# A change to a kernel

A Trainium2 kernel in raw Bass. Each change is traced through the code before it is run; then its result is given, and at the end why.

## The inputs

From the reference program:

~~~python
kernel_name = 'mk_xattn_ffn_d2_seqx_r8_12bbb5'
~~~

The reference program's inputs, by name, type and shape:

~~~text
x: float32 [4, 512, 128]
ctx_1024: float32 [4, 32, 128]
L0_xattn_ln_m_g: float32 [128]
L0_xattn_ln_m_b: float32 [128]
L0_xattn_ln_l_g: float32 [128]
L0_xattn_ln_l_b: float32 [128]
L0_xattn_Wq: float32 [128, 1024]
L0_xattn_Wkv: float32 [128, 2048]
L0_xattn_Wout: float32 [1024, 128]
L0_ffn_router_w: float32 [128, 8]
L0_ffn_router_b: float32 [8]
L0_ffn_w1: float32 [8, 128, 1024]
L0_ffn_w2: float32 [8, 512, 128]
L1_xattn_w_q: float32 [128, 128]
L1_xattn_w_kv: float32 [128, 16]
L1_xattn_w_concat: float32 [128, 128]
L1_ffn_Wr: float32 [128, 8]
L1_ffn_Wg: float32 [8, 128, 256]
L1_ffn_Wu: float32 [8, 128, 256]
L1_ffn_Wd: float32 [8, 256, 128]
~~~

## The kernel

This version passes the check below. Parts that the changes do not touch are left out, as marked.

~~~python
from contextlib import ExitStack
import concourse.bass as bass
from concourse import mybir
F32 = mybir.dt.float32
F32R = mybir.dt.float32r
I32 = mybir.dt.int32
U32 = mybir.dt.uint32
ALU = mybir.AluOpType
ACT = mybir.ActivationFunctionType
AX = mybir.AxisListType
P = 128
BANK = 512
EPS = 1e-5
class Steps:
    def __init__(self, sem, names):
        self.sem, self.names = sem, names
    def at(self, run, name):
        return self.sem, run * len(self.names) + self.names.index(name) + 1
# ... lines 19 to 28 left out
def build(nc, x, ctx, lnm_g, lnm_b, lnl_g, lnl_b, Wq, Wkv, Wout, rw, rb, w1, w2, cq, ckv, cc, Wr, Wg, Wu, Wd, out):
    B, S, D = x.shape
    M = ctx.shape[1]
# ... lines 32 to 34 left out
    E = rw.shape[1]
    F_B = w2.shape[1]
    F_D = Wd.shape[1]
    HC = 16
    DC = D // HC
    TPB = S // P
    NT = B * TPB
# ... lines 42 to 44 left out
    N = B * S
    ROW = D + 2
    TILES_B = (N - E) // P + E
    TILES_D = (2 * N - E) // P + E
    KNOWN = [(B - 1, B), (2, 3, B)]
# ... lines 50 to 57 stand in the diff
    with ExitStack() as stack:
        def sb(name, *shape, dt=F32):
            return stack.enter_context(nc.sbuf_tensor(name, [P, *shape], dt))
        def sem(name):
            return stack.enter_context(nc.semaphore(name))
        X = sb("X", NT, D)
        NRM = sb("NRM", TPB, ROW)
        WC = sb("WC", 4, D)
# ... lines 66 to 72 left out
        IDENT = sb("IDENT", P)
# ... lines 74 to 96 left out
        PSUMS = sb("PSUMS", 2, 2, S)
# ... lines 98 to 104 left out
        RW = sb("RW", 2, E)
        RB = sb("RB", E)
        RBT = RB[:, :].unsqueeze(1).broadcast_to([P, TPB, E])
# ... lines 108 to 121 stand in the diff
        ROW_OF = sb("ROW_OF", TILES_D, dt=I32)
        DONE = sb("DONE", E)
# ... lines 124 to 131 stand in the diff
            def sb1(name, *shape):
                return first.enter_context(nc.sbuf_tensor(name, [P, *shape], F32R))
            WH = sb1("WH", 3, INNER)
# ... lines 135 to 139 left out
            KH = sb1("KH", 2, S)
            KL = sb1("KL", 2, S)
# ... lines 142 to 155 stand in the diff
        C_BUFS = PTC[:, :, :, :].rearrange("p a b n -> p (a b n)")
        KBD = C_BUFS[:, 0:B * P].rearrange("p (b h k) -> p b h k", b=B, h=4)
        TOPC = C_BUFS[:, BANK:2 * BANK].rearrange("p (t c n) -> p t c n", t=TPB, c=4)
        TOPROWC = C_BUFS[:, 2 * BANK:3 * BANK]
        MINUSC = C_BUFS[:, 3 * BANK:3 * BANK + P]
        VBD = C_BUFS[:, 3 * BANK + P:3 * BANK + P + B * 32].rearrange("p (b n) -> p b n", b=B)
        SUMBD = C_BUFS[:, 3 * BANK + P + B * 32:3 * BANK + P + (B + 1) * 32]
        PSUM = stack.enter_context(nc.psum_tensor("PSUM", [P, 8, BANK], F32))
# ... lines 164 to 166 left out
        INTS = [PSUMS[:, 0, i, 0:E * NT].bitcast(I32) for i in range(2)]
        TOKEN_INTS = PSUMS[:, 0, 0, E * NT:E * NT + NT].bitcast(I32)
        NORMS = [BIG[:, 2, i * TPB * ROW:(i + 1) * TPB * ROW] for i in range(2 * B - 1)]
        NORM = [NORMS[b].rearrange("p (t n) -> p t n", t=TPB) for b in range(B)]
        NORM2 = [NORMS[B + b].rearrange("p (t n) -> p t n", t=TPB) for b in range(B - 1)] + [NRM[:, :, :]]
        FEAT = [OT[:, b, :] for b in range(B)]
        QT = [NORMS[b][:, 0:S] for b in range(B)]
        OC = PSUMS[:, :, 0, :]
# ... lines 175 to 181 stand in the diff
        ld_ctx, ld_g, ld_wq, ld_wk, ld_wv, ld_wout, ld_r, ld_c = (
            sem(f"ld_{n}") for n in ("ctx", "g", "wq", "wk", "wv", "wout", "r", "c"))
        s_gt, s_gk = sem("gains_turned"), sem("gains_kept")
        ld_w1, ld_w2, ld_d1, ld_d2 = (sem(f"ld_{n}") for n in ("w1", "w2", "d1", "d2"))
        cleared = [sem("cleared_b"), sem("cleared_d")]
        s_sent = [[sem(f"rows_{w}{i}") for i in "01"] for w in "bd"]
        s_x = [sem(f"list_tile_{i}") for i in range(8)]
# ... lines 189 to 196 stand in the diff
        runs = ["ctx", ("a", 0)]
        for b in range(B):
            runs += [("a", b + 1)] * (b + 1 < B) + [("r0", b - 1)] * (b > 0)
        runs += [("r0", B - 1)]
        RUN_OF = {name: i for i, name in enumerate(runs)}
        LN = Steps(sem("ln"), ["stats", "aggr"])
        LNP = Steps(sem("ln_pool"), ["eps", "less", "rstd", "bias"])
        s_nrm = sem("normed")
        LNB = [Steps(sem(f"ln_{b}"), ["stats", "aggr"]) for b in range(B)]
        LNBP = [Steps(sem(f"ln_pool_{b}"), ["eps", "less", "rstd", "bias"]) for b in range(B)]
# ... lines 207 to 211 left out
        TURN_OF = {name: i + 1 for i, name in enumerate(turns)}
        s_tr = sem("lane_turned")
        CTD = Steps(sem("ctx_dve"), ["ct", "low", "raw"])
        s_cth = sem("ctx_high")
        XTD = Steps(sem("features_dve"), ["feat", "low"])
# ... lines 217 to 236 left out
        RD0 = Steps(sem("route_b_dve"), R0)
        RP0 = Steps(sem("route_b_pe"), ["logits", "count"])
        s_re0 = sem("route_b_exp")
        RD1 = [Steps(sem(f"route_d_dve{b}"), R1) for b in range(B)]
        RP1 = [Steps(sem(f"route_d_pe{b}"), ["turn", "logits", "count"]) for b in range(B)]
        RA1 = [Steps(sem(f"route_d_act{b}"), ["xf", "exp"]) for b in range(B)]
        s_copied = sem("row_copies")
        TABLES = Steps(sem("tables"), ["has", "used", "mul", "shift", "incl", "incl2", "passed", "moved", "row", "row_of",
                                       "exp", "w_of"])
# ... lines 246 to 253 stand in the diff
        CMASKS = Steps(sem("masks"), ["one", "from", "head", "topc", "minus0", "minus1", "minus2", "minus3", "minus4"])
        CD = Steps(sem("kv_dve"), ["wk", "ctrep", "krep", "vrep", "mask4"])
        CP = Steps(sem("kv_pe"), ["k", "v"])
        s_kb, s_vb = sem("kb"), sem("vb")
        s_taken = [sem("taken_b"), sem("taken_d")]
        CPP = [Steps(sem(f"c_pe{b}"), ["turn", "q", "top", "topturn", "scores", "sums", "pv", "made"]) for b in range(B)]
        CPA = [Steps(sem(f"c_act{b}"), ["feat", "q", "toprow", "exp0", "exp1"]) for b in range(B)]
        CPD = [Steps(sem(f"c_dve{b}"), ["top0", "top1", "rec", "normed"]) for b in range(B)]
        s_cadd = sem("c_added")
        TAKES_BANKS = {"values", "context_values", "qk", "top", "max_turn", "scores", "context_scores", "context_sums", "spread", "out", "a_turn", "r0_turn", "r0_logits", "r0_run"}
        ITERATION = (
            "E A B PC CA0 C CA1 O0 ADD CS V qk p0 p1 t0 s0 t1 p2 t2 D s1 t3 p3 t4 P0 P2 s2 s3 rows mt O1 OUT "
# ... lines 266 to 269 left out
        for g in range(2 * B):
            put(GROUP * g + GROUP - 1, "CS", "context_scores", g)
            for half in range(2 if g < 2 * B - 1 else 0):
                put(GROUP * (g + 1) + 1, "PC", "context_sums", (g, half))
                put(GROUP * (g + 1) + 1, f"CA{half}", "context_add", (g, half))
# ... lines 275 to 325 left out
        last = 2 * B - 1
        for at in ITERATION:
# ... lines 328 to 374 left out
        def stage(which):
            FF, tiles = (F_B, TILES_B) if which == 0 else (F_D, TILES_D)
            return FF, tiles, 0 if which == 0 else TILES_B
# ... lines 378 to 384 left out
        def tile_banks(which, j):
            if which == 0:
                return (3 if j == 1 else 7, (2, 0)[j % 2], (6, 5)[j % 2]) if j < EARLY[0] else (6 + j % 2, (2, 0)[j % 2], 4 + j % 2)
            return (6, 5)[j % 2] if j < 4 else (7, 5)[j % 2], j % 3, (6, 4)[j % 2]
        def fetched(g):
            return s_x[g % 8], 16 * (g // 8 + 1)
        def scattered(g):
            return s_y[g % 8], 16 * (g // 8 + 1)
        def sync_program(sp):
# ... lines 394 to 396 left out
            for i, v in enumerate((lnl_g, lnl_b, lnm_g, lnm_b)):
# ... lines 398 to 403 left out
            sp.dma_start(RW[:, 0, :], rw).then_inc(ld_r, 16)
            sp.dma_start(RW[:, 1, :], Wr).then_inc(ld_r, 16)
# ... lines 406 to 412 stand in the diff
                    sp.dma_start(view[:, a:z, :], EMPTY[:, :].unsqueeze(1).broadcast_to([P, z - a, ROW])).then_inc(cleared[which], 16)
            sp.wait_ge(*CTD.at(0, "raw"))
            sp.wait_ge(s_vctx, 1)
# ... lines 416 to 421 stand in the diff
            sp.wait_ge(s_vp, B * KT)
            for c in range(F_B // P):
# ... lines 424 to 432 left out
            for which in range(2):
                FF, n_tiles, before = stage(which)
                for j in range(n_tiles):
                    if j in FIRST[which]:
                        sp.wait_ge(*table_made(which, j, "row_of"))
# ... lines 438 to 447 stand in the diff
                sp.wait_ge(s_vb, B + 1)
                if which == 1:
                    sp.wait_ge(*CPP[B - 1].at(0, "pv"))
                for k in range(which + 1):
                    for b in range(B):
                        sp.dma_start(PT[:, 2 * k, b, :].rearrange("p (t n) -> p t n", t=TPB),
                                     RES[which][k * N + b * S:k * N + (b + 1) * S, :].rearrange("(p t) n -> p t n", p=P)
                                     ).then_inc(s_back[k][b], 16)
                if which == 0:
                    sp.wait_ge(s_dn, TILES_B)
                    for i, w in enumerate((Wg, Wu)):
# ... lines 459 to 467 left out
        def pool_program(pool):
            pool.memset(IDENT[:, :], 0.0).then_inc(CONST.sem, 1)
            pool.wait_ge(*CONST.at(0, "ident0"))
            pool.affine_select(out=IDENT[:, :], in_=IDENT[:, :], compare_op=ALU.not_equal, fill=1.0, base=0,
                               pattern=[[-1, P]], channel_multiplier=1).then_inc(CONST.sem, 1)
# ... lines 473 to 480 stand in the diff
                pool.memset(MINUS_F, 0.0).then_inc(CONST.sem, 1)
                pool.memset(ROWS_F[:, :, :], 1.0).then_inc(CONST.sem, 1)
                pool.memset(SPREAD_F, 0.0).then_inc(CONST.sem, 1)
                for k in range(2):
                    pool.wait_ge(*CONST.at(0, f"minus{k}"))
                    pool.affine_select(out=MINUS_F, in_=MINUS_F, compare_op=ALU.not_equal, fill=-1.0, base=-64 * k,
                                       pattern=[[0, P]], channel_multiplier=1).then_inc(CONST.sem, 1)
                pool.wait_ge(*CONST.at(0, "rows0"))
                pool.memset(ROWS_F[:, 0:GROUP, 0:GROUP], 0.0).then_inc(CONST.sem, 1)
                pool.wait_ge(*CONST.at(0, "rows1"))
# ... lines 491 to 494 left out
                pool.wait_ge(*CONST.at(0, "rows_c0"))
                pool.affine_select(out=ROWS_F[:, GROUP, 0:GROUP], in_=ROWS_F[:, GROUP, 0:GROUP], compare_op=ALU.is_ge, fill=0.0,
                                   base=0, pattern=[[-M, GROUP]], channel_multiplier=1).then_inc(CONST.sem, 1)
# ... lines 498 to 504 stand in the diff
                    pool.wait_ge(*CONST.at(0, f"spread{k}"))
                    for p in range(GROUP):
                        for half in range(2):
                            part = SPREAD_F[:, p, 64 * half:64 * half + 64]
                            last = pool.affine_select(out=part, in_=part, compare_op=ALU.not_equal, fill=1.0,
                                                      base=-(64 * k + 32 * half + p), pattern=[[0, 64]], channel_multiplier=1)
                    last.then_inc(CONST.sem, 1)
                for i in range(E):
                    last = pool.memset(TIE[:, :, i:i + 1], float(E - i))
                last.then_inc(CONST.sem, 1)
                pool.wait_ge(*CONST.at(0, "ones"))
                pool.affine_select(out=LOWER[:, :], in_=ONES[:, :], compare_op=ALU.is_gt, fill=0.0, base=0, pattern=[[1, P]],
                                   channel_multiplier=-1).then_inc(CONST.sem, 1)
                pool.memset(INCL[:, :, :], 1.0).then_inc(CONST.sem, 1)
                pool.wait_ge(*CONST.at(0, "incl0"))
                pool.affine_select(out=INCL[:, :, :], in_=INCL[:, :, :], compare_op=ALU.is_ge, fill=0.0, base=0,
                                   pattern=[[1, E], [-1, E]], channel_multiplier=0).then_inc(CONST.sem, 1)
                for which in range(2):
                    for i in range(E):
                        last = pool.memset(RUN[:, which, 0, i:i + 1], float(i * N))
                last.then_inc(CONST.sem, 1)
                pool.memset(NEXT[:, E - 1:E], float(N)).then_inc(CONST.sem, 1)
            def scale_and_bias(lane, made, normed, run, j, n, twice=False):
# ... lines 528 to 530 left out
                if twice:
                    pool.tensor_scalar(RSTD[:, j, 0:n], MV[:, j, 0:n, 1], 1.0 + EPS, EPS * EPS, ALU.mult, ALU.add).then_inc(made.sem, 1)
                else:
                    pool.tensor_scalar(RSTD[:, j, 0:n], MV[:, j, 0:n, 1], EPS, None, ALU.add).then_inc(made.sem, 1)
                pool.tensor_scalar(NMR[:, j, 0:n], MV[:, j, 0:n, 0], -1.0, None, ALU.mult).then_inc(made.sem, 1)
# ... lines 536 to 538 left out
                pool.tensor_tensor(NMR[:, j, 0:n], NMR[:, j, 0:n], RSTD[:, j, 0:n], ALU.mult).then_inc(made.sem, 1)
            def send(which, b, rows, parts):
                for k, t in parts:
                    pool.indirect_dma_start(
                        LIST[which], bass.IndirectOffsetOnAxis(ap=SLOT[:, b % 2, k, t:t + 1].bitcast(U32), axis=0),
# ... lines 544 to 554 stand in the diff
            for name, a, place, banks in order_a:
                if name == "a_rstd":
                    scale_and_bias(LN, LNP, s_nrm, RUN_OF["a", a], 0, TPB, twice=True)
# ... lines 558 to 564 stand in the diff
                    i, kt = a
                    pool.wait_ge(s_exp, SCORED[name, a])
                    if i == 0:
# ... lines 568 to 572 left out
                    pool.tensor_tensor(PSUMS[:, i % 2], PTT[:, i % 2, 0] if kt == 1 else PSUMS[:, i % 2], PTT[:, i % 2, kt],
                                       ALU.add).then_inc(s_ps, 1)
                elif name == "masks":
                    pool.wait_ge(s_sc, len(scored))
                    pool.memset(CMASK[:, :], 1.0).then_inc(CMASKS.sem, 1)
                    pool.wait_ge(*CMASKS.at(0, "one"))
                    pool.affine_select(out=CMASK[:, :], in_=CMASK[:, :], compare_op=ALU.is_ge, fill=0.0, base=0,
                                       pattern=[[-DC, HC]], channel_multiplier=1).then_inc(CMASKS.sem, 1)
                    pool.wait_ge(*CMASKS.at(0, "from"))
                    pool.affine_select(out=CMASK[:, :], in_=CMASK[:, :], compare_op=ALU.is_ge, fill=0.0, base=DC - 1,
                                       pattern=[[DC, HC]], channel_multiplier=-1).then_inc(CMASKS.sem, 1)
# ... lines 584 to 587 left out
                    for c in range(4):
                        pool.wait_ge(*CMASKS.at(0, f"minus{c}"))
                        pool.affine_select(out=MINUSC.rearrange("p (h k) -> p h k", h=4), in_=MINUSC.rearrange("p (h k) -> p h k", h=4),
                                           compare_op=ALU.not_equal, fill=-1.0, base=-32 * c, pattern=[[-1, 4], [0, M]],
                                           channel_multiplier=1).then_inc(CMASKS.sem, 1)
                    pool.tensor_copy(SUMBD.rearrange("p (h d) -> p h d", h=4),
                                     ROWS_F[:, GROUP, 0:4].unsqueeze(2).broadcast_to([P, 4, DC])).then_inc(s_vb, 1)
                elif name == "kv_spread":
                    pool.wait_ge(*CD.at(0, "mask4"))
                    for b in range(B):
                        pool.tensor_tensor(KBD[:, b, :, :], CMASK4[:, :].unsqueeze(2).broadcast_to([P, 4, M]),
                                           KREP[:, b * M:(b + 1) * M].unsqueeze(1).broadcast_to([P, 4, M]), ALU.mult).then_inc(s_kb, 1)
                        pool.tensor_tensor(VBD[:, b, :].rearrange("p (h d) -> p h d", h=4),
                                           ROWS_F[:, GROUP, 0:4].unsqueeze(2).broadcast_to([P, 4, DC]),
                                           VREP[:, b, :].unsqueeze(1).broadcast_to([P, 4, DC]), ALU.mult).then_inc(s_vb, 1)
                elif name == "ev":
                    scatter(0, a)
            for j in range(EARLY[0], TILES_B):
                scatter(0, j)
            for name, a in order_c:
                if name == "c_scale":
                    scale_and_bias(LNB[a], LNBP[a], s_nrmb[a], 0, a, TPB)
# ... lines 610 to 616 stand in the diff
                elif name == "r_back":
                    send(1, a, [NORM[a], NORM2[a]], [(1, t) for t in range(TPB)])
            for j in range(TILES_D):
                scatter(1, j)
        def scalar_program(act):
# ... lines 622 to 628 left out
            def nrm(t):
                return NRM[:, t, 0:D]
            normalise(RUN_OF["ctx"], 1, lambda t: CTX, lambda t: CTXN, 1)
            def round_weights(w, ld):
                act.wait_ge(ld, 16)
                act.activation(WH[:, w, :], WA[:, w * INNER:(w + 1) * INNER], ACT.Copy).then_inc(s_wh, 1)
            def round_context_keys(part):
                act.wait_ge(s_kc, part + 1)
                act.activation(KCH[:, part * GROUP:(part + 1) * GROUP, :].rearrange("p n m -> p (n m)"), PSUM[:, 7 - part, :],
                               ACT.Copy).then_inc(s_kch, 1)
            def keep_weights(which, j):
                FF, n_tiles, before = stage(which)
                g = before + j
                if j in FIRST[which]:
                    act.wait_ge(*table_made(which, j, "w_of"))
                if j == 0:
                    act.wait_ge(*((ld_w1, 48) if which == 0 else (ld_d1, 32)))
# ... lines 646 to 659 stand in the diff
                if which == 0:
                    keep_weights(which, first)
                    keep_weights(which, first + 1)
                for j in range(first, n_tiles):
                    silu(which, j)
                    if j + 2 < n_tiles:
# ... lines 666 to 668 left out
            act.activation(CTH[:, :], CT, ACT.Copy).then_inc(s_cth, 1)
            round_weights(0, ld_wq)
            normalise(RUN_OF["a", 0], 0, x_of(0), nrm, TPB)
            def split_features(b):
# ... lines 673 to 677 left out
                act.activation(XTH[:, k, :], XT[:, :], ACT.Copy).then_inc(s_xth, 1)
# ... lines 679 to 681 left out
            act.wait_ge(*CONST.at(0, "minus2"))
            act.activation(MINUS[:, :], MINUS_F, ACT.Copy).then_inc(s_const_r, 1)
            for name, a, place, banks in order_a:
                if name == "values":
# ... lines 686 to 689 left out
                    act.activation(V[:, b % 2, kt, :].rearrange("p (a n) -> p a n", a=2), PSUM[:, place:place + 2, :],
                                   ACT.Copy).then_inc(s_v, 1)
                elif name == "context_values":
                    act.wait_ge(s_vctx, 1)
                    act.activation(VC[:, :, :, :].rearrange("p (a b) g n -> p a (b g n)", a=2), PSUM[:, place:place + 2, :],
                                   ACT.Copy).then_inc(s_vc, 1)
                elif name == "context_keys":
                    round_context_keys(a)
                elif name == "spread_rounded":
                    act.wait_ge(*CONST.at(0, "spread"))
                    act.activation(SPREAD[:, :, :], SPREAD_F, ACT.Copy).then_inc(s_const_r, 1)
                elif name == "qk":
# ... lines 702 to 704 left out
                    act.activation(QH[:, a % 2, :], PSUM[:, place, :], ACT.Copy).then_inc(s_qkh, 1)
                    act.activation(KH[:, a % 2, :], PSUM[:, place + 1, :], ACT.Copy).then_inc(s_qkh, 1)
                    if a >= GROUP:
                        act.wait_ge(s_sc, context_of(a // GROUP - 1))
                    act.activation(QF[:, a % GROUP, :], PSUM[:, place, :], ACT.Copy).then_inc(s_qkh, 1)
                elif name == "max_turn":
# ... lines 711 to 713 left out
                    act.activation(TOPROW[:, a % GROUP, :], PSUM[:, place, :], ACT.Copy).then_inc(s_toprow, 1)
# ... lines 715 to 731 left out
                elif name == "pv" and a[1] == KT - 1:
# ... lines 733 to 736 left out
                    act.activation(OT[:, i % OTS, :], PSUM[:, 6, :], ACT.Copy).then_inc(s_ot, 1)
                elif name == "one_over" and a[1] == 0:
# ... lines 739 to 742 left out
                    act.activation(REC[0:64, :], PSUM[0:64, 7, :], ACT.Copy).then_inc(s_half, 1)
                elif name == "one_over" and a[1] == 3:
# ... lines 745 to 748 left out
                    act.activation(RECS[0:64, :], REC[0:64, :], ACT.Copy).then_inc(s_rech, 1)
# ... lines 750 to 769 left out
            for name, a in order_c:
                if name == "c_norm":
                    normalise(0, a, x_of(a), lambda t: NORM[a][:, t, 0:D], TPB, LNBP[a], s_nrmb[a])
                elif name == "c_feat":
                    act.wait_ge(*CPP[a].at(0, "turn"))
                    act.activation(FEAT[a], PSUM[:, 6, :], ACT.Copy).then_inc(CPA[a].sem, 1)
                elif name == "c_q":
                    act.wait_ge(*CPP[a].at(0, "q"))
                    act.activation(QT[a], PSUM[:, 6, :], ACT.Copy).then_inc(CPA[a].sem, 1)
                elif name == "c_topturn":
# ... lines 780 to 782 left out
                    act.activation(TOPROWC, PSUM[:, 6, :], ACT.Copy).then_inc(CPA[a].sem, 1)
# ... lines 784 to 790 left out
                elif name == "r_norm":
                    normalise(1, a, x_of(a), lambda t: NORM[a][:, t, 0:D], TPB, LNBP[a], s_nrmb[a])
                elif name == "r_turn":
                    act.wait_ge(*RP1[a].at(0, "turn"))
                    act.activation(FEAT[a], PSUM[:, 7, :], ACT.Copy).then_inc(RA1[a].sem, 1)
# ... lines 796 to 803 stand in the diff
                elif name == "ew":
                    keep_weights(1, a)
# ... lines 806 to 808 left out
        def vector_program(dve):
            def x_of(b):
                return lambda t: X[:, b * TPB + t, :]
            def features(b, bank):
# ... lines 813 to 819 left out
                dve.tensor_scalar(XT[:, :], PSUM[:, bank, :], GAINS[:, 0:1], GAINS[:, 1:2], ALU.mult, ALU.add).then_inc(XTD.sem, 1)
# ... lines 821 to 850 left out
            dve.tensor_scalar(CT, PSUM[:, 7, 0:P], GAINS[:, 2:3], GAINS[:, 3:4], ALU.mult, ALU.add).then_inc(CTD.sem, 1)
# ... lines 852 to 862 left out
            def first_largest(steps, run, names, vals, top, hot, tmp, tmp2, part):
# ... lines 864 to 867 left out
                else:
                    dve.wait_ge(*steps.at(run, names[1]))
                    dve.wait_ge(*CONST.at(0, "tie"))
                    dve.tensor_tensor(tmp, tmp, TIE[:, :, :], ALU.mult).then_inc(steps.sem, 1)
# ... lines 872 to 875 left out
            def route(which, step, b, steps, run, rows, bank):
# ... lines 877 to 882 left out
                def tell(i):
                    i.then_inc(steps.sem, 1)
# ... lines 885 to 906 left out
                elif step == "run":
# ... lines 908 to 910 left out
                    else:
# ... lines 912 to 914 left out
                        dve.wait_ge(s_copied, b + 1)
# ... lines 916 to 920 left out
                    for t in range(TPB):
# ... lines 922 to 926 left out
                        tell(dve.tensor_tensor(RUN[:, which, at + 1, :], RUN[:, which, at, :],
                                               PSUM[:, bank, (TPB + t) * E:(TPB + t + 1) * E], ALU.add))
                    after("run3")
                    tell(dve.tensor_tensor(place, RUN[:, which, b * TPB:(b + 1) * TPB, :], by_tile, ALU.add))
                elif step == "slot":
# ... lines 932 to 935 left out
                    tell(dve.tensor_tensor(share, ROUT[:, b % 2, 2:2 + n], place.unsqueeze(1).broadcast_to([P, n, TPB, E]), ALU.mult))
                    after("share")
                    tell(dve.tensor_reduce(place_f, share, AX.X, ALU.add))
                    after("slotf")
                    tell(dve.tensor_copy(SLOT[:, b % 2, 0:n, :], place_f))
                    if which == 0:
                        dve.wait_ge(s_re0, b + 1)
                        tell(dve.tensor_reduce(sm, ex, AX.X, ALU.add))
# ... lines 944 to 952 stand in the diff
                dve.wait_ge(*made)
                if before:
                    dve.wait_ge(*before)
                dve.tensor_tensor(xb, xb, PSUM[:, bank, :].rearrange("p (t n) -> p t n", t=TPB), ALU.add).then_inc(added, 1)
            def tables(which, level, part):
# ... lines 958 to 960 left out
                end = FIRST[which][level + 1] if early else stage(which)[1]
# ... lines 962 to 969 left out
                def tell(i):
                    i.then_inc(steps.sem, 1)
                if part == "used":
                    dve.wait_ge(s_lin, 1)
                    dve.wait_ge(*CONST.at(0, "incl"))
                    if level:
                        dve.wait_ge(*table_made(which, FIRST[which][level - 1], "base"))
# ... lines 977 to 979 left out
                    else:
                        dve.wait_ge(s_dn, TILES_B)
# ... lines 982 to 1008 left out
                elif part == "moved":
                    after("passed")
                    tell(dve.tensor_tensor(sh, pa, shift.unsqueeze(1).broadcast_to([1, n, E]), ALU.mult))
                    after("moved")
                    tell(dve.tensor_reduce(r, sh, AX.X, ALU.add))
                elif part == "rows":
                    after("row")
                    tell(dve.tensor_tensor(ROW_OF[0:1, first:first + n], r, LINB[0:1, 0:n] if level else LIN[0:1, 0:n], ALU.add))
                    tell(dve.tensor_reduce(c, pa, AX.X, ALU.add))
                elif part == "columns":
                    after("exp")
                    tell(dve.tensor_scalar(W_OF[0:1, first:first + n], c, float(E - 1), float(BANK), ALU.min, ALU.mult))
                else:
                    after("incl2")
                    if level:
                        tell(dve.scalar_tensor_tensor(out=DONE[0:1, :], in0=incl, scalar=float(n * P), in1=DONE[0:1, :],
                                                      op0=ALU.min, op1=ALU.add))
                    else:
                        tell(dve.tensor_scalar(DONE[0:1, :], incl, float(n * P), None, ALU.min))
                    after("done")
                    dve.wait_ge(*CONST.at(0, "next"))
                    tell(dve.scalar_tensor_tensor(out=NEXT[0:1, 0:E - 1], in0=DONE[0:1, 1:E], scalar=float(N), in1=DONE[0:1, 0:E - 1],
# ... lines 1031 to 1058 stand in the diff
                up = PSUM[:, bank + 1, :] if FF == BANK else PSUM[:, bank, FF:2 * FF]
                sl = SIL[:, (before + j) % 3, 0:FF]
                dve.wait_ge(s_sil, before + j + 1)
                dve.tensor_tensor(sl, sl, up, ALU.mult).then_inc(s_hid, 1)
# ... lines 1063 to 1071 stand in the diff
                if which == 0:
                    keep_x(which, first)
                    keep_x(which, first + 1)
                for j in range(first, n_tiles + LAG[which]):
                    if which == 1 and j - first < len(TABLE_PARTS):
                        tables(which, 2, TABLE_PARTS[j - first])
                    if j < n_tiles:
                        gated(which, j)
                    if j + 2 < n_tiles:
                        keep_x(which, j + 2)
                    if which == 1 or j >= first + LAG[which]:
                        scaled(which, j - LAG[which])
            for name, a, place, banks in order_a:
# ... lines 1085 to 1092 stand in the diff
                    dve.wait_ge(*CONST.at(0, "iota1"))
                    dve.tensor_copy(LIN[:, :], INTS[1][:, :]).then_inc(s_lin, 1)
                elif name == "qk":
# ... lines 1096 to 1111 left out
                elif name == "max_turn":
# ... lines 1113 to 1115 left out
                    else:
                        dve.wait_ge(*CONST.at(0, "topt"))
                    dve.tensor_reduce(TOPT[:, 0:P].rearrange("p (h n) -> p n h", h=2)[:, 0:16 * TPB:16, :],
                                      TOPS[:, :, :, :].rearrange("p t a h -> p t h a"), AX.X, ALU.max).then_inc(s_comb, 1)
                elif name == "one_over":
                    g, c = a
                    cols = slice(c * P, (c + 1) * P)
                    if c == 0:
                        dve.wait_ge(s_half, g + 1)
                        dve.tensor_tensor(REC[0:64, :], REC[0:64, :], PSUM[64:128, 7, :], ALU.add).then_inc(s_sums, 1)
# ... lines 1126 to 1133 left out
                elif name == "spread":
# ... lines 1135 to 1137 left out
                    dve.tensor_tensor(ot, ot, PSUM[:, place:place + 2, :], ALU.mult).then_inc(s_on, 1)
                elif name == "context_add":
                    g, half = a
                    pair = GROUP * g + 2 * half
                    dve.wait_ge(s_bc, 4 * g + half + 1)
                    dve.wait_ge(s_ot, pair + 2)
                    ot = OT[:, pair % OTS:pair % OTS + 2, :]
                    dve.tensor_tensor(ot, ot, PSUM[:, sums_at[a]:sums_at[a] + 2, :], ALU.add).then_inc(s_on, 1)
                elif name == "add":
# ... lines 1147 to 1164 left out
                elif name[0:3] == "r0_" and name not in ("r0_rstd", "r0_out"):
                    route(0, name[3:], a, RD0, a, [NRM], place)
# ... lines 1167 to 1174 stand in the diff
                    keep_x(0, a)
                elif name == "es":
# ... lines 1177 to 1179 left out
                elif name == "kv_copies":
                    dve.wait_ge(ld_c, 48)
                    dve.tensor_copy(WKREP.rearrange("p (h d) -> p h d", h=HC),
                                    WC[:, 2, 0:DC].unsqueeze(1).broadcast_to([P, HC, DC])).then_inc(CD.sem, 1)
# ... lines 1184 to 1186 left out
                    dve.tensor_copy(CTREP[:, :, :, :], CTRAW[:, :].rearrange("p (b k) -> p b k", b=B).unsqueeze(2).broadcast_to(
                        [P, B, 4, M])).then_inc(CD.sem, 1)
                elif name == "kv_kept":
# ... lines 1190 to 1193 left out
                    dve.tensor_reduce(CMASK4[:, :], CMASK[:, :].rearrange("p (c h) -> p h c", c=4), AX.X, ALU.add).then_inc(CD.sem, 1)
            experts(0, EARLY[0])
            def take_back(which, k, b):
# ... lines 1197 to 1202 left out
                dve.tensor_tensor(xb, xb, PT[:, 2 * k, b, :].rearrange("p (t n) -> p t n", t=TPB), ALU.add).then_inc(s_taken[which], 1)
            for name, a in order_c:
# ... lines 1205 to 1218 left out
                elif name == "c_pv":
# ... lines 1220 to 1227 left out
                    dve.tensor_tensor(OC[:, a % 2, :], PSUM[:, 4, :], REC[:, :], ALU.mult).then_inc(CPD[a].sem, 1)
# ... lines 1229 to 1233 left out
                elif name == "r_logits":
                    route(1, "logits", a, RD1[a], 0, [NORM[a], NORM2[a]], 7)
                    route(1, "top", a, RD1[a], 0, [NORM[a], NORM2[a]], 7)
                elif name in ("r_hot", "r_rest", "r_slot"):
                    route(1, name[2:], a, RD1[a], 0, [NORM[a], NORM2[a]], 7)
                elif name == "r_run":
                    route(1, "run", a, RD1[a], 0, [NORM[a], NORM2[a]], 7)
# ... lines 1241 to 1248 stand in the diff
                    gated(1, a)
            experts(1, BEGUN)
# ... lines 1251 to 1253 left out
        def tensor_program(pe):
            free = {i: None for i in range(8)}
            def claim(*banks):
                for bank in banks:
                    if free[bank]:
                        pe.wait_ge(*free[bank])
            def release(banks, by):
                for bank in banks:
                    free[bank] = by
            def turned(bank, src, n, done):
                claim(bank)
                for t in range(n):
                    last = pe.transpose(PSUM[:, bank, t * P:(t + 1) * P], src(t), IDENT[:, :])
# ... lines 1267 to 1271 left out
            def keep_busy(bank, n):
                claim(bank)
                for _ in range(n):
# ... lines 1275 to 1281 stand in the diff
                pe.wait_ge(*fetched(g))
                claim(bank)
# ... lines 1284 to 1290 stand in the diff
                g = before + j
                bank = tile_banks(which, j)[1]
                both = (bank, bank + 1) if FF == BANK else (bank,)
                pe.wait_ge(s_xt, g + 1)
                claim(*both)
                pe.wait_ge(s_ws, g + 1)
                for f in range(2 * FF // P):
                    n, c = divmod(f * P, BANK)
                    last = pe.matmul(PSUM[:, bank + n, c:c + P], WS[:, g % 2, n, c:c + P], XGT[:, g % 3, :], start=True, stop=True)
                if j + 1 < n_tiles and j + 1 not in FIRST[which]:
# ... lines 1301 to 1303 left out
            def down(which, j):
                FF, n_tiles, before = stage(which)
                g, NF = before + j, FF // P
                bank = tile_banks(which, j)[2]
# ... lines 1308 to 1311 left out
                claim(bank)
# ... lines 1313 to 1315 left out
                last.then_inc(s_dn, 1)
                free[bank] = s_ysc, g + 1
            def experts(which, first):
                n_tiles = stage(which)[1]
# ... lines 1320 to 1329 left out
            pe.wait_ge(*CONST.at(0, "ident"))
            pe.wait_ge(ld_g, 64)
            pe.transpose(PSUM[:, 4, 0:4], GROWS, IDENT[0:4, 0:4]).then_inc(s_gt, 1)
# ... lines 1333 to 1355 left out
            for name, a, place, banks in order_a:
# ... lines 1357 to 1439 left out
                elif name == "context_scores":
                    b, half = divmod(a, 2)
                    ctx_b = slice(b * M, (b + 1) * M)
                    pe.wait_ge(s_qkh, 3 * GROUP * (a + 1))
                    if b == 0:
                        pe.wait_ge(s_kcf, half + 1)
# ... lines 1446 to 1472 left out
                elif name == "context_sums":
                    g, half = a
# ... lines 1475 to 1487 left out
                elif name == "rows":
# ... lines 1489 to 1492 left out
                    for k in range(2):
                        for h in range(2):
                            row = 64 * k + 32 * h
# ... lines 1496 to 1502 left out
                    if a == ALL - 1:
                        pe.wait_ge(s_exp, scores_of(a))
                        for kt in range(2, KT):
                            for h in range(2):
                                row = 64 + 32 * h
# ... lines 1508 to 1572 left out
            for name, a in order_c:
                if name == "c_feat":
                    pe.wait_ge(s_nrmb[a], 1)
                    turned(6, lambda t: NORM[a][:, t, 0:D], TPB, CPP[a].sem)
# ... lines 1577 to 1631 left out
                elif name == "r_turn":
                    pe.wait_ge(s_nrmb[a], 2)
                    turned(7, lambda t: NORM[a][:, t, 0:D], TPB, RP1[a].sem)
# ... lines 1635 to 1689 left out
~~~

## The check

Each version is built for the chip and then run in the instruction-level simulator with its race detector on. The run must end, and the outputs must be finite and agree with the reference within bounds. A version can fail by a data race, a semaphore race, a deadlock, NaN or inf, wrong values, a read of memory that it has not written, or a refusal by the build. The simulator fills memory that was never written with NaN and refuses most reads of bytes that still belong to an earlier tile.

## Change 1, to the kernel above

~~~diff
--- before.py
+++ after.py
@@ -50,8 +50,10 @@
     FIRST = [(0, *(-(-((w + 1) * k * S - E * (P - 1)) // P) - w for k in KNOWN[w][:-1])) for w in range(2)]
     EARLY = [FIRST[0][1], FIRST[1][1]]
     BEGUN = 2
+    SCALED = 16
     LAG = (1, 2)
     GROUP = 4
+    RING = 12
     OTS = GROUP + 2
     ALL = B * PAIRS
     assert D == P and B * M == P and S == BANK and HC * M == BANK
@@ -108,14 +110,14 @@
         TIE = sb("TIE", TPB, E)
         ROUT = sb("ROUT", 2, 6, TPB, E)
         RSM = sb("RSM", 2, 8, TPB)
-        FILL = sb("FILL", TPB)
         PLACE = sb("PLACE", 2, 3, TPB, E)
         SLOT = sb("SLOT", 2, 2, TPB, dt=I32)
         RUN = sb("RUN", 2, NT + 1, E)
         LOWER = sb("LOWER", P)
-        JP = sb("JP", TILES_D)
         TOKEN = sb("TOKEN", 2 * NT)
         EMPTY = sb("EMPTY", ROW)
+        LIST_ROWS = [E * N + TILES_B * P, E * N + TILES_D * P]
+        NUMBERS = [sb(f"NUMBERS_{w}", LIST_ROWS[i] // P, dt=I32)[:, :] for i, w in enumerate("bd")]
         LIN = sb("LIN", E * NT)
         INCL = sb("INCL", E, E)
         TAB = sb("TAB", 4, E)
@@ -124,8 +126,6 @@
         NEXT = sb("NEXT", E)
         LINB = sb("LINB", TILES_D)
         W_OF = sb("W_OF", TILES_D, dt=I32)
-        IDX = sb("IDX", 8, dt=I32)
-        DUMP = sb("DUMP", TILES_D)
         KREP = PT[:, 1, 0, 0:P]
         VREP = sb("VREP", B, DC)
         with ExitStack() as first:
@@ -142,14 +142,14 @@
         W2ALL = sb("W2ALL", E * F_B)
         SIL = sb("SIL", 3, BANK)
         XGT = sb("XGT", 3, P)
-        XG = sb("XG", 8, ROW)
+        XG = sb("XG", RING, ROW)
         PASSED = sb("PASSED", TILES_D, E)
         SHIFT = sb("SHIFT", TILES_D, E)
         HAS = sb("HAS", E, NT)
         TAB8 = sb("TAB8", E, E)
         LINROW = sb("LINROW", 2, TILES_D)
         WS = sb("WS", 2, 2, BANK)
-        YS = sb("YS", 8, P)
+        YS = sb("YS", SCALED, P)
         CMASK = sb("CMASK", HC)
         CMASK4 = sb("CMASK4", 4)
         CTREP = PT[:, 0, 2, :].rearrange("p (b c k) -> p b c k", b=B, c=4)
@@ -175,7 +175,7 @@
         def dram(name, rows, width):
             return nc.dram_tensor(name, [rows, width], F32, kind="Internal").ap()
         LIST = [dram("lists_b", E * N + TILES_B * P, ROW), dram("lists_d", E * N + TILES_D * P, ROW)]
-        RES = [dram("results_b", N + TILES_B * P, D), dram("results_d", 2 * N + TILES_D * P, D)]
+        RES = [dram("results_b", N + LIST_ROWS[0], D), dram("results_d", 2 * N + LIST_ROWS[1], D)]
         x_v = x.rearrange("b (p t) d -> p b t d", p=P)
         out_v = out.rearrange("b (p t) d -> p b t d", p=P)
         ld_x = [sem(f"ld_x{b}") for b in range(B)]
@@ -189,8 +189,8 @@
         s_y = [sem(f"result_rows_{i}") for i in range(8)]
         s_back = [[sem(f"back_b{b}") for b in range(B)], [sem(f"back_d{b}") for b in range(B)]]
         s_stored = sem("stored")
-        CONST = Steps(sem("consts"), ["ident0", "ident", "half", "ones", "empty0", "empty", "topt", "minus0", "rows0", "spread0",
-                                      "minus1", "minus2", "rows1", "rows", "rows_c0", "rows_c1", "rows_c", "iota0", "iota2", "iota1",
+        CONST = Steps(sem("consts"), ["ident0", "ident", "half", "ones", "empty", "numbers", "topt", "minus0", "rows0", "spread0",
+                                      "minus1", "minus2", "rows1", "rows", "rows_c0", "rows_c1", "rows_c", "iota2", "iota1",
                                       "spread1", "spread", "tie", "lower", "incl0", "incl", "run", "next"])
         s_lin = sem("lin")
         s_jp = sem("jp")
@@ -246,8 +246,7 @@
         EARLY_TABLES = Steps(sem("early_tables"), ["has", "used", "mul", "shift", "incl", "incl2", "passed", "moved", "row",
                                                    "row_of", "exp", "w_of", "done", "next", "base"])
         MID_TABLES = Steps(sem("mid_tables"), EARLY_TABLES.names)
-        s_dump = sem("dump_rows")
-        s_tx, s_xt, s_fill, s_idx = sem("list_turned"), sem("list_kept"), sem("fill"), sem("row_index")
+        s_tx, s_xt = sem("list_turned"), sem("list_kept")
         s_ws = sem("expert_weights_kept")
         s_gu, s_sil, s_hid = sem("gate_up"), sem("silu"), sem("hidden")
         s_dn, s_ysc = sem("down"), sem("scaled")
@@ -406,7 +405,7 @@
             sp.dma_start(RB[:, :], rb.rearrange("(a e) -> a e", a=1).broadcast_to([P, E])).then_inc(ld_r, 16)
             sp.wait_ge(*CONST.at(0, "empty"))
             for which in range(2):
-                view = LIST[which].rearrange("(p n) w -> p n w", p=P)
+                view = LIST[which].rearrange("(n p) w -> p n w", p=P)
                 n = LIST[which].shape[0] // P
                 for i in range(4):
                     a, z = i * n // 4, (i + 1) * n // 4
@@ -416,6 +415,12 @@
             sp.dma_start(WC[:, 0, :], cq).then_inc(ld_c, 16)
             sp.dma_start(WC[:, 1, :], cc).then_inc(ld_c, 16)
             sp.dma_start(WC[:, 2, 0:2 * DC], ckv).then_inc(ld_c, 16)
+            sp.wait_ge(*CONST.at(0, "numbers"))
+            for which in range(2):
+                view = LIST[which].rearrange("(n p) w -> p n w", p=P)
+                sp.wait_ge(cleared[which], 64)
+                with nc.allow_non_contiguous_dma(reason="one number of each row"):
+                    sp.dma_start(view[:, :, D:D + 1], NUMBERS[which].bitcast(F32).unsqueeze(2)).then_inc(cleared[which], 16)
             sp.wait_ge(s_pv, (B - 1) * PAIRS)
             sp.dma_start(W1U.rearrange("p (e n) -> p e n", e=E), w1[:, :, F_B:].rearrange("e p n -> p e n")).then_inc(ld_w1, 16)
             sp.wait_ge(s_qk, ALL)
@@ -438,10 +443,12 @@
                         known = KNOWN[which][FIRST[which].index(j)]
                         for b in (known - 2, known - 1):
                             sp.wait_ge(*rows_done(which, b))
+                    if before + j >= RING:
+                        sp.wait_ge(*scattered(before + j - RING))
                     if before + j >= 8:
-                        sp.wait_ge(s_ysc, before + j - 7)
-                    at = sp.value_load(ROW_OF[0:1, j:j + 1], min_val=0, max_val=E * N + (n_tiles - 1) * P)
-                    sp.dma_start(XG[:, (before + j) % 8, :], LIST[which][bass.ds(at, P), :]).then_inc(s_x[(before + j) % 8], 16)
+                        sp.wait_ge(*fetched(before + j - 8))
+                    at = sp.value_load(ROW_OF[0:1, j:j + 1])
+                    sp.dma_start(XG[:, (before + j) % RING, :], LIST[which][bass.ds(at, P), :]).then_inc(s_x[(before + j) % 8], 16)
                 for g in range(before + n_tiles - 8, before + n_tiles):
                     sp.wait_ge(*scattered(g))
                 sp.wait_ge(s_kb, B)
@@ -473,8 +480,9 @@
             pool.memset(MINUS_HALF[:, :], -0.5).then_inc(CONST.sem, 1)
             pool.memset(ONES[:, :], 1.0).then_inc(CONST.sem, 1)
             pool.memset(EMPTY[:, :], 0.0).then_inc(CONST.sem, 1)
-            pool.wait_ge(*CONST.at(0, "empty0"))
-            pool.memset(EMPTY[:, D:D + 1], -1.0).then_inc(CONST.sem, 1)
+            for which in range(2):
+                last = pool.iota(NUMBERS[which], [[P, LIST_ROWS[which] // P]], base=(which + 1) * N, channel_multiplier=1)
+            last.then_inc(CONST.sem, 1)
             pool.wait_ge(*CONST.at(0, "half"))
             def constants():
                 pool.memset(TOPT[:, :], 0.0).then_inc(CONST.sem, 1)
@@ -498,7 +506,6 @@
                 pool.wait_ge(*CONST.at(0, "rows_c1"))
                 pool.affine_select(out=ROWS_F[:, GROUP, 0:GROUP], in_=ROWS_F[:, GROUP, 0:GROUP], compare_op=ALU.is_ge, fill=0.0,
                                    base=M - 1, pattern=[[M, GROUP]], channel_multiplier=-1).then_inc(CONST.sem, 1)
-                pool.iota(INTS[0][:, 0:TILES_D], [[P, TILES_D]], base=0, channel_multiplier=1).then_inc(CONST.sem, 1)
                 pool.iota(TOKEN_INTS, [[S, B], [1, TPB]], base=0, channel_multiplier=TPB).then_inc(CONST.sem, 1)
                 pool.iota(INTS[1][:, :], [[P, E * NT]], base=0, channel_multiplier=0).then_inc(CONST.sem, 1)
                 for k in range(2):
@@ -544,11 +551,10 @@
                         rows[k][:, t, :], None).then_inc(s_sent[which][b % 2], 16)
             def scatter(which, j):
                 g = stage(which)[2] + j
-                pool.wait_ge(s_idx, g + 1)
                 pool.wait_ge(s_ysc, g + 1)
                 pool.indirect_dma_start(
-                    RES[which], bass.IndirectOffsetOnAxis(ap=IDX[:, g % 8:g % 8 + 1].bitcast(U32), axis=0),
-                    YS[:, g % 8, :], None).then_inc(s_y[g % 8], 16)
+                    RES[which], bass.IndirectOffsetOnAxis(ap=XG[:, g % RING, D:D + 1].bitcast(U32), axis=0),
+                    YS[:, g % SCALED, :], None).then_inc(s_y[g % 8], 16)
             scale_and_bias(LN, LNP, s_nrm, RUN_OF["ctx"], 1, 1)
             scale_and_bias(LN, LNP, s_nrm, RUN_OF["a", 0], 0, TPB, twice=True)
             constants()
@@ -558,7 +564,7 @@
                 elif name == "r0_rstd":
                     scale_and_bias(LN, LNP, s_nrm, RUN_OF["r0", a], 0, TPB)
                 elif name == "r0_send":
-                    pool.wait_ge(cleared[0], 64)
+                    pool.wait_ge(cleared[0], 80)
                     pool.wait_ge(*RD0.at(a, "wt0"))
                     send(0, a, [NRM], [(0, t) for t in range(TPB)])
                 elif name == "scores" and a[1] in ((1, 2, 3) if a[0] < ALL - 1 else (1,)):
@@ -610,7 +616,7 @@
                 elif name == "r_scale":
                     scale_and_bias(LNB[a], LNBP[a], s_nrmb[a], 1, a, TPB)
                 elif name == "r_front":
-                    pool.wait_ge(cleared[1], 64)
+                    pool.wait_ge(cleared[1], 80)
                     pool.wait_ge(s_copied, a + 1)
                     pool.wait_ge(*RD1[a].at(0, "slot"))
                     send(1, a, [NORM[a], NORM2[a]], [(0, t) for t in range(TPB)])
@@ -646,14 +652,12 @@
                 if g >= 2:
                     act.wait_ge(s_gu, g - 1)
                 n = 2 * FF // BANK
-                at = act.value_load(W_OF[0:1, j:j + 1], min_val=0, max_val=(E - 1) * BANK)
+                at = act.value_load(W_OF[0:1, j:j + 1])
                 act.activation(WS[:, g % 2, 0:n, :], BIG[:, 0:n, bass.ds(at, BANK)], ACT.Copy).then_inc(s_ws, 1)
             def silu(which, j):
                 FF, n_tiles, before = stage(which)
                 g = before + j
                 act.wait_ge(s_gu, g + 1)
-                if g >= 3:
-                    act.wait_ge(s_dn, g - 2)
                 act.activation(SIL[:, g % 3, 0:FF], PSUM[:, tile_banks(which, j)[1], 0:FF], ACT.Silu).then_inc(s_sil, 1)
             def experts(which, first):
                 n_tiles = stage(which)[1]
@@ -796,8 +800,8 @@
                     act.wait_ge(s_nrmb[a], 2)
                     act.activation(NORM2[a][:, :, 0:D], NORM[a][:, :, 0:D], ACT.Copy)
                     act.wait_ge(s_jp, 2)
-                    act.activation(NORM[a][:, :, D], TOKEN[:, a * TPB:(a + 1) * TPB], ACT.Copy)
-                    act.activation(NORM2[a][:, :, D], TOKEN[:, NT + a * TPB:NT + (a + 1) * TPB], ACT.Copy).then_inc(s_copied, 1)
+                    act.activation(NORM[a][:, :, D].bitcast(I32), TOKEN[:, a * TPB:(a + 1) * TPB], ACT.Copy)
+                    act.activation(NORM2[a][:, :, D].bitcast(I32), TOKEN[:, NT + a * TPB:NT + (a + 1) * TPB], ACT.Copy).then_inc(s_copied, 1)
                 elif name == "r_rest":
                     act.wait_ge(*RD1[a].at(0, "diff"))
                     act.activation(RSM[:, a % 2, 3], RSM[:, a % 2, 2], ACT.Exp).then_inc(RA1[a].sem, 1)
@@ -944,9 +948,9 @@
                         after("sum")
                         tell(dve.reciprocal(rc, sm))
                 else:
-                    dve.wait_ge(s_jp, 2)
+                    dve.wait_ge(s_jp, 1)
                     after("rc")
-                    tell(dve.tensor_scalar(rows[0][:, :, D], TOKEN[:, b * TPB:(b + 1) * TPB], 0.0, None, ALU.add))
+                    tell(dve.tensor_scalar(rows[0][:, :, D].bitcast(I32), TOKEN[:, b * TPB:(b + 1) * TPB], 0.0, None, ALU.add))
                     tell(dve.tensor_copy(rows[0][:, :, D + 1], rc))
             def add_to_x(b, bank, made, added, before):
                 xb = X[:, b * TPB:(b + 1) * TPB, :]
@@ -1031,28 +1035,12 @@
                                                   op0=ALU.add, op1=ALU.subtract))
                     tell(dve.tensor_scalar(LINB[0:1, 0:stage(which)[1] - end], LIN[0:1, 0:stage(which)[1] - end], DONE[0:1, 0:1], None, ALU.add))
             TABLE_PARTS = ("used", "shift", "passed", "moved", "rows", "columns")
-            def dump_rows(which):
-                FF, n_tiles, before = stage(which)
-                if which == 1:
-                    dve.wait_ge(s_idx, TILES_B)
-                dve.tensor_scalar(DUMP[:, 0:n_tiles], JP[:, 0:n_tiles], float((which + 1) * N + 1), None, ALU.add).then_inc(s_dump, 1)
             def keep_x(which, j):
                 g = stage(which)[2] + j
-                r = g % 8
                 dve.wait_ge(s_tx, g + 1)
                 if g >= 3:
                     dve.wait_ge(s_gu, g - 2)
                 dve.tensor_copy(XGT[:, g % 3, :], PSUM[:, tile_banks(which, j)[0], 0:P]).then_inc(s_xt, 1)
-                o = FILL[:, g % TPB:g % TPB + 1]
-                dve.wait_ge(*fetched(g))
-                dve.wait_ge(s_dump, which + 1)
-                if g >= TPB:
-                    dve.wait_ge(s_idx, g - TPB + 1)
-                dve.tensor_scalar(o, XG[:, r, D:D + 1], 0.0, DUMP[:, j:j + 1], ALU.is_lt, ALU.mult).then_inc(s_fill, 1)
-                dve.wait_ge(s_fill, g + 1)
-                if g >= 8:
-                    dve.wait_ge(*scattered(g - 8))
-                dve.tensor_tensor(IDX[:, r:r + 1], o, XG[:, r, D:D + 1], ALU.add).then_inc(s_idx, 1)
             def gated(which, j):
                 FF, n_tiles, before = stage(which)
                 bank = tile_banks(which, j)[1]
@@ -1063,9 +1051,9 @@
             def scaled(which, j):
                 g = stage(which)[2] + j
                 dve.wait_ge(s_dn, g + 1)
-                if g >= 8:
-                    dve.wait_ge(*scattered(g - 8))
-                dve.tensor_scalar(YS[:, g % 8, :], PSUM[:, tile_banks(which, j)[2], 0:D], XG[:, g % 8, D + 1:D + 2], None,
+                if g >= SCALED:
+                    dve.wait_ge(*scattered(g - SCALED))
+                dve.tensor_scalar(YS[:, g % SCALED, :], PSUM[:, tile_banks(which, j)[2], 0:D], XG[:, g % RING, D + 1:D + 2], None,
                                   ALU.mult).then_inc(s_ysc, 1)
             def experts(which, first):
                 n_tiles = stage(which)[1]
@@ -1085,8 +1073,6 @@
                 if name == "context_kept":
                     keep_context_keys(a)
                 elif name == "counters":
-                    dve.wait_ge(*CONST.at(0, "iota0"))
-                    dve.tensor_copy(JP[:, :], INTS[0][:, 0:TILES_D]).then_inc(s_jp, 1)
                     dve.wait_ge(*CONST.at(0, "iota2"))
                     dve.tensor_scalar(TOKEN[:, NT:2 * NT], TOKEN_INTS, float(N), None, ALU.add)
                     dve.tensor_copy(TOKEN[:, 0:NT], TOKEN_INTS).then_inc(s_jp, 1)
@@ -1167,8 +1153,6 @@
                 elif name == "e_tables":
                     for part in (TABLE_PARTS[0:4], (), ("columns",), ("done",))[a]:
                         tables(0, 0, part)
-                    if a == 2:
-                        dump_rows(0)
                 elif name == "table":
                     tables(0, 1, TABLE_PARTS[a])
                 elif name == "ek":
@@ -1241,8 +1225,6 @@
                 elif name == "e_tables":
                     for part in TABLE_PARTS + ("done",):
                         tables(1, a, part)
-                    if a == 0:
-                        dump_rows(1)
                 elif name == "ek":
                     keep_x(1, a)
                 elif name == "eh":
@@ -1275,7 +1257,7 @@
                     pe.matmul(PSUM[:, bank, :], MINUS[:, :], SPREAD[:, :, :], start=True, stop=True)
             column = [{}, {}]
             def read_column(which, j):
-                column[which][j] = pe.value_load(W_OF[0:1, j:j + 1], min_val=0, max_val=(E - 1) * BANK)
+                column[which][j] = pe.value_load(W_OF[0:1, j:j + 1])
             def turn_x(which, j):
                 g = stage(which)[2] + j
                 bank = tile_banks(which, j)[0]
@@ -1284,7 +1266,7 @@
                 if j in FIRST[which]:
                     pe.wait_ge(*table_made(which, j, "w_of"))
                     read_column(which, j)
-                pe.transpose(PSUM[:, bank, 0:P], XG[:, g % 8, 0:D], IDENT[:, :]).then_inc(s_tx, 1)
+                pe.transpose(PSUM[:, bank, 0:P], XG[:, g % RING, 0:D], IDENT[:, :]).then_inc(s_tx, 1)
                 free[bank] = s_xt, g + 1
             def gate_up(which, j):
                 FF, n_tiles, before = stage(which)
~~~

### Trace

1. Hunks in diff order.
- Constants: `SCALED = 16` and `RING = 12` are added.
- Buffers: `FILL`, `JP`, `IDX` and `DUMP` go, `LIST_ROWS` and `NUMBERS_b/d` (I32) arrive, `XG` grows 8→12 and `YS` 8→16.
- DRAM: `RES` grows to N (or 2N) + `LIST_ROWS`.
- Semaphores: `CONST` names lose `empty0` and `iota0` and gain `numbers`. `s_dump`, `s_fill` and `s_idx` go.
- SP: the list view becomes `(n p)`. A DMA of numbers takes `cleared` to 80. Tile loads wait on `scattered(g-12)` and `fetched(g-8)`, and `value_load` bounds go.
- Pool: `iota` into `NUMBERS`; `iota0` is gone; `scatter` takes its offsets from `XG[..., D]`; `cleared` waits become 80.
- ACT: `silu` loses its `s_dn` wait, and the token columns are written as I32.
- DVE: the `s_jp` wait goes 2→1, `dump_rows` and the index work go, `scaled` uses `SCALED`, and `counters` loses the JP copy.
- PE: `XG` is indexed by `RING`, and bounds go.

2. `CONST` order. Pool emits ident0, ident, half, ones, one memset of `EMPTY` (empty), then two `iota`s with one increment (numbers). That is six increments for the first six names. Later, with the `iota0` instruction and its name both removed, `rows_c` is followed by `iota2` and `iota1`. Names and increments stay in step. Does the single increment cover the first `iota`? Each Q7 core starts an instruction only after finishing its share of the one before, and completion needs all eight cores, so the second completion covers the first. Closed.

3. Number values. `[[P, n]]`, base (which+1)·N, multiplier 1 gives base + P·i + p. The view `(n p)` puts list row i·P+p at partition p, index i. The largest value is (which+1)·N + LIST_ROWS−1, which is the last row of the new `RES`. Empty rows therefore go to distinct rows past the results. The fill of zeros is awaited at 64 (four DMAs) before the numbers DMA, and `send` waits for 80. Closed for bounds and order.

4. DMA of numbers: one 4-byte element per list row. Descriptors per engine are 128/16 · LIST_ROWS/P = 8 per list-row column. For E=8, N=2048 and about 39 tiles that is 8·167 = 1336 plus one, below the 65,535 that the Trainium skill's DMA page allows. `bitcast(F32)` on `NUMBERS` means no cast. Closed.

5. Token numbers as I32. DVE `tensor_scalar` and ACT Copy compute in fp32 and convert to I32 on write; values below 2^24 are exact. The indirect DMA moves raw bits. PE reads `XG[..., 0:D]` only, and `scaled` reads D+1, so the integer bits are not used in arithmetic. Closed.

6. `silu` without `s_dn`. Slot g%3 was last read by `down(g-3)`. The remaining wait is `s_gu >= g+1`, raised by `gate_up(g)`. The skill's TensorE page says matmuls complete in program order, so the wait covers `down(g-3)` if PE issues it before `gate_up(g)`. That loop (lines 1320 to 1329) is left out. DVE's lag of 1 or 2 fits such an order, but it stays unproved.

7. `XG` reuse. Load 12 waits `scattered(0)`: the scatter that reads column D has finished, it was issued after `s_ysc >= 1` (column D+1 read), and that followed the tile's PE work. For a middle trip, load 20 waits `scattered(8)`. The bytes are free if the wait means what it says.

8. Does it? `scattered(0)` is `s_y[0] >= 16`. Scatter 8 also increments `s_y[0]`. Before, `scaled(8)` waited `scattered(0)`, so the two could not be in flight together. Now `scaled(8)` has no such wait (8 < 16). Scatter 8 waits only `s_ysc >= 9`, and load 8 waits only `fetched(0)`. So scatters 0 and 8 may be in flight on one semaphore while SP waits for 16 at load 12. The skill's DMA page says in that case that a later DMA's early engine completions can fill the count. For g ≥ 16, `scaled` waits `scattered(g-16)`, and load g−4 has waited for the same scatter, so at most two overlap, g−8 and g, if that wait means what it says. This is a semaphore race by the code. It needs scatter 0 to be still partly unfinished after tile 8 is computed.

9. The loads' own semaphores: s_x[g%8] is protected by the added `fetched(g-8)` wait on SP before load g. Closed.

10. `s_jp`. Before, `counters` raised it twice: `dve.tensor_copy(JP[:, :], ...).then_inc(s_jp, 1)` and `dve.tensor_copy(TOKEN[:, 0:NT], TOKEN_INTS).then_inc(s_jp, 1)`. The first is removed. The DVE reader in `route` follows: `dve.wait_ge(s_jp, 1)`. Does the ACT reader follow? In the hunk at line 796 the line `act.wait_ge(s_jp, 2)` is unchanged context, directly before the two new I32 copies. The value reached is now 1.

11. Could another increment exist? The old threshold 2 had to mean that `TOKEN` was written, and the two printed increments reach exactly 2 with the `TOKEN` copy second. The `counters` branch prints whole to the `s_lin` copy, which raises another semaphore. No printed line raises `s_jp` a second time, and the name stood for the removed `JP` buffer. So the ACT queue stops at its first such copy.

12. Consequences. `s_copied` is raised after that wait, by the second copy. Pool's `r_front` waits `s_copied >= a+1`, so the first send of stage D never goes. DVE's `run` step also has `dve.wait_ge(s_copied, b + 1)`. SP's loads of stage D wait for tables and rows that these produce. ACT, Pool, DVE and SP all stay waiting, on every schedule.

13. Remaining places. `scatter` without `s_idx`: column D is in `XG` since `fetched(g)`, which PE waited on before the tile's work, and `s_ysc` follows that work. Dropping `value_load` bounds changes no value. Per partition `XG` grows by 2080 B and `YS` by 4096 B, and `NUMBERS` is added, less small removals; the total cannot be formed from the printed lines.

14. Ranking. The semaphore overlap of step 8 lies earlier, in stage B, and a strict detector may name it first, but it depends on a scatter lasting many tiles. The stop of step 11 holds on every schedule: one increment against a wait for two. The forecast is a hang, with the semaphore race as the alternative.

Verdict before the run: it deadlocks (chance of passing: 3 in 100).

### Result

The version failed with a semaphore race.

~~~text
SemaphoreRace: Pool (I-1299) increments semaphore 132:result_rows_0 from 16 to 32 and is not ordered after SP (I-194)'s wait for it >= 16, which can be met by Pool (I-1267) (incremented it to 16) and also by this update: on hardware the wait may pass after either.
~~~

## Trying a fix

Step 8 found it: Pool's I-1267 is likely scatter 0, I-1299 scatter 8, and SP's I-194 the `scattered(0)` wait for 16 on `result_rows_0`. Pool has to wait for scatter g-8 before scatter g, and step 11's ACT wait on `s_jp` must fall to 1.

~~~diff
--- before.py
+++ after.py
@@ -553,4 +553,6 @@
                 g = stage(which)[2] + j
                 pool.wait_ge(s_ysc, g + 1)
+                if g >= 8:
+                    pool.wait_ge(*scattered(g - 8))
                 pool.indirect_dma_start(
                     RES[which], bass.IndirectOffsetOnAxis(ap=XG[:, g % RING, D:D + 1].bitcast(U32), axis=0),
@@ -800,5 +802,5 @@
                     act.wait_ge(s_nrmb[a], 2)
                     act.activation(NORM2[a][:, :, 0:D], NORM[a][:, :, 0:D], ACT.Copy)
-                    act.wait_ge(s_jp, 2)
+                    act.wait_ge(s_jp, 1)
                     act.activation(NORM[a][:, :, D].bitcast(I32), TOKEN[:, a * TPB:(a + 1) * TPB], ACT.Copy)
                     act.activation(NORM2[a][:, :, D].bitcast(I32), TOKEN[:, NT + a * TPB:NT + (a + 1) * TPB], ACT.Copy).then_inc(s_copied, 1)
~~~

Each scatter is now issued after the full count of the one eight before it, so its increment follows every increment that an SP or DVE wait counts. No semaphore or buffer is added, and `YS` keeps sixteen slots. The new Pool wait needs only an already issued DMA, so it closes no cycle. ACT now passes `s_jp`. The left-out order of `down` and `gate_up` behind `silu` is the remaining risk. Chance of passing: 85 in 100.

The patched version passed the check.

The pass bears out both edits together. The wait in `scatter` cures the overlap, and no run tested the `s_jp` line alone; the patched version was not run on a chip. Given up is the overlap of a scatter with the one eight before it, and Pool's queue halts meanwhile; `YS` keeps sixteen slots and `XG` twelve. `silu`, whose order the forecast left to unprinted lines, passed without its `s_dn` wait.

## Why change 1 failed

The rule behind the message: an increment that a wait does not count must be ordered after that wait, or after the increments that it does count. Before the change `scaled` waited `scattered(g - 8)` in front of the `s_ysc` increment that `scatter` needs, and `keep_x` did the same in front of its `s_idx` increment. Either wait kept two scatters on one semaphore of `s_y` apart, and the change removed both.

The second fault has its own rule: when an increment is removed and none takes its place, the threshold of every wait whose count included it must fall with it.

A chip could be harmed too (not run): the Trainium skill's DMA page says that with two DMAs on one semaphore the later one's early engine completions can fill the count. `scaled(16)` waits for the same count before it overwrites `YS` slot 0, which scatter 0 may still be reading.

The trace in hindsight. Step 14 went wrong. Step 8 had found the pair, but step 14 ranked it below the hang because "it depends on a scatter lasting many tiles". That, like the last sentence of step 8, is a condition for harm on a chip; the checker asks only about order. Program order would have shown which comes first: Pool runs `for j in range(EARLY[0], TILES_B):` with `scatter(0, j)` before `for name, a in order_c:`, where `r_front` waits on `s_copied`. So scatter 8 precedes the stalled sends.

The second fault, in steps 10 to 12, is sound by the printed lines. The first run ended before it, so the hang itself was never shown; the patched version passed with `act.wait_ge(s_jp, 1)`.

Step 4's E=8 follows from the printed `E = rw.shape[1]` and the listed `L0_ffn_router_w: float32 [128, 8]`. Its N=2048 follows from the printed `assert`, `HC = 16` and `BANK = 512`, which give M=32, B=4 and S=512. The 39 tiles, 167 and 1336 follow from these by the printed formulas.

To carry over. When a buffer's ring is lengthened and its reuse wait moves with it, check whether that wait also kept apart the DMAs that share a semaphore indexed by the old length. A found semaphore race is to be ranked by where it stands in program order, not by how unlikely the timing looks.
